# A change to a kernel

A Trainium2 kernel in raw Bass. Each change is traced through the code before it is run; then its result is given, and at the end why.

## The inputs

From the reference program:

~~~python
kernel_name = 'mk_perceiver_d2_seqx_r4_be23e5'
~~~

The reference program's inputs, by name, type and shape:

~~~text
x: float32 [32, 32, 256]
ctx_1024: float32 [32, 257, 256]
L0_xattn_w_q: float32 [256, 256]
L0_xattn_w_k: float32 [256, 256]
L0_xattn_w_v: float32 [256, 256]
L0_xattn_w_o: float32 [256, 256]
L0_xattn_b_o: float32 [256]
L0_attn_norm_w: float32 [256]
L0_attn_W_in: float32 [1024, 256]
L0_attn_conv_w: float32 [512, 1, 4]
L0_attn_conv_b: float32 [512]
L0_attn_W_x: float32 [192, 512]
L0_attn_W_dt: float32 [512, 64]
L0_attn_b_dt: float32 [512]
L0_attn_A_log: float32 [512, 64]
L0_attn_Dp: float32 [512]
L0_attn_W_out: float32 [256, 512]
L0_ffn_g1: float32 [256]
L0_ffn_g2: float32 [256]
L0_ffn_Wq: float32 [256, 256]
L0_ffn_Wkc: float32 [64, 256]
L0_ffn_Wvc: float32 [64, 256]
L0_ffn_Wo: float32 [256, 256]
L0_ffn_Wr: float32 [8, 256]
L0_ffn_expert_bias: float32 [8]
L0_ffn_sW1: float32 [256, 256]
L0_ffn_sW2: float32 [256, 256]
L0_ffn_sW3: float32 [256, 256]
L0_ffn_eW1: float32 [8, 256, 256]
L0_ffn_eW2: float32 [8, 256, 256]
L0_ffn_eW3: float32 [8, 256, 256]
L1_attn_Wq: float32 [256, 256]
L1_attn_Wk: float32 [256, 256]
L1_attn_Wv: float32 [256, 256]
L1_attn_conv_q: float32 [256, 4]
L1_attn_conv_k: float32 [256, 4]
L1_attn_conv_v: float32 [256, 4]
L1_attn_W_init: float32 [1, 16, 16, 16]
L1_attn_ln_gamma: float32 [16]
L1_attn_ln_beta: float32 [16]
L1_attn_Wg: float32 [256, 256]
L1_attn_Wo: float32 [256, 256]
L1_ffn_gate_w: float32 [256, 8]
L1_ffn_gate_b: float32 [8]
L1_ffn_w1: float32 [8, 256, 512]
L1_ffn_b1: float32 [8, 512]
L1_ffn_w2: float32 [8, 512, 256]
L1_ffn_b2: float32 [8, 256]
~~~

## The kernel

This version passes the check below. Parts that the changes do not touch are left out, as marked.

~~~python
from contextlib import ExitStack
import concourse.bass as bass
import numpy as np
from concourse import mybir
ALU = mybir.AluOpType
ACT = mybir.ActivationFunctionType
AX = mybir.AxisListType
F32 = mybir.dt.float32
BF16 = mybir.dt.bfloat16
U32 = mybir.dt.uint32
P = 128
B = 32
L = 32
T = B * L
D = 256
DC = D // P
HALF = 512
NH = T // HALF
TT = T // P
SK = 257
XH = 16
DK = D // XH
HPC = P // DK
DI = 512
IC = DI // P
NS = 64
# ... lines 27 to 30 left out
NORMS = [(0, "xn", 2), (1, "mn", 2), (1, "mr", 0), (2, "fn", 2), (2, "fr", 0), (2, "f2", 0), (3, "dn", 2),
         (4, "tn", 2), (5, "gn", 2)]
DENSE = [(0, "xq", 4, 0, 4), (0, "xw", 4, 0, 0), (1, "mi", 8, 0, 8), (1, "mo", 4, 0, 0),
# ... lines 34 to 41 stand in the diff
         + [(1, "once_3", "m_ea", 1), (1, "once_4", "m_eat", 1), (1, "once_5", "m_eaev", 1)]
         + [(stage, f"turn_{n}", name, events) for n, (name, events, later) in enumerate(TURNS)
            for stage, name, events in ((1, name, events), (4, later, 0))]
         + [(2, f"slot_wt{j}", f"fe_wt{j}", 32 * (E // 2 + j)) for j in range(2)]
         + [(3, f"slot_ctx{j}", f"d_ctx{j}", 16 * (TT // 2)) for j in range(2)]
         + [(3, "tile_qblk", "d_ms", TT), (3, "tile_norm", "d_tm", TT), (3, "tile_rec", "d_add", TT)]
         + [(3, "once_3", "d_m2", 1), (3, "once_4", "d_bb", 1), (3, "once_5", "d_tsq", 1)]
# ... lines 49 to 55 stand in the diff
        self.nc, self.ctx, self.made, self.base = nc, ctx, {}, {}
        self.count = {}
        for stage, n, means in NORMS:
            if stage >= first:
                for kind, events in (("in", 1), ("mean", means), ("xc", means), ("sq", NH), ("var", NH), ("sd", NH), ("rec", NH), ("bc", NH),
                                     ("out", NH if means else NH * DC)):
                    self.add(f"{n}_{kind}", f"norm_{kind}", events)
        for stage, n, groups, a, d in DENSE:
            if stage >= first:
                for kind, events in (("mm", groups), ("ev_a", a), ("ev_d", d)):
                    self.add(f"{n}_{kind}", f"dense_{kind}", events)
# ... lines 67 to 78 left out
    def at(self, name, n):
        return self[name], self.base.get(name, (name, 0))[1] + n
class Chain:
    def __init__(self, eng, sem):
        self.eng, self.sem, self.n = eng, sem, 0
    def link(self, ins):
        self.n += 1
        ins.then_inc(self.sem, 1)
        self.eng.wait_ge(self.sem, self.n)
# ... lines 88 to 92 left out
def build(nc, A, out, first=0, last=5):
    ctx = ExitStack()
    with ctx:
        S = Sems(nc, ctx, first)
        ar = ctx.enter_context(nc.sbuf_tensor("arena", [P, 51 * 1024], F32))
        ps = ctx.enter_context(nc.psum_tensor("ps", [P, 8, HALF], F32))
        dist = nc.dram_tensor("dist", (3, T, 87), F32, kind="Internal").ap()
        def view(off, *shape):
            n = int(np.prod(shape))
            v = ar[:, off:off + n]
            if len(shape) == 1:
                return v
            names = "abcd"[:len(shape)]
            return v.rearrange(f"p ({' '.join(names)}) -> p {' '.join(names)}", **dict(zip(names, shape)))
        def bview(off, *shape):
            n = int(np.prod(shape))
            v = ar[:, off:off + (n + 1) // 2].bitcast(BF16)
            if len(shape) == 1:
                return v
            names = "abcd"[:len(shape)]
            return v.rearrange(f"p ({' '.join(names)}) -> p {' '.join(names)}", **dict(zip(names, shape)))
        K = 1024
        xT = view(0, DC, T)
        CONST = 44 * K
        EXTRA = 46 * K + 64
        ident = view(CONST, P)
# ... lines 119 to 124 left out
        U = [view(2 * K * n, DC, T) for n in range(23)]
# ... lines 126 to 128 left out
        def load(sp, name, *pairs, shared=None):
            if shared:
                S.add(name, shared, 16 * len(pairs))
            for dst, src in pairs:
                sp.dma_start(dst, src).then_inc(S[name], 16)
            dma_n[name] = 16 * len(pairs)
        def half(v, c, h):
            return v[:, c, h * HALF:(h + 1) * HALF]
# ... lines 137 to 148 left out
        def norm_pe(pe, name, src, sq, rms=False):
# ... lines 150 to 169 left out
        def norm_act(act, name, src, sq, eps_n, rms=False):
            for h in range(NH):
# ... lines 172 to 175 left out
                nc.scalar.activation(sq[:, :, h * HALF:(h + 1) * HALF], src[:, :, h * HALF:(h + 1) * HALF],
                                     ACT.Square).then_inc(S[f"{name}_sq"], 1)
            for h in range(NH):
                act.wait_ge(*S.at(f"{name}_var", h + 1))
                nc.scalar.activation(n_sd[:, 4 * h:4 * h + 4], ps[:, h, 4 * h:4 * h + 4], ACT.Sqrt,
                                     bias=eps[:, eps_n:eps_n + 1]).then_inc(S[f"{name}_sd"], 1)
        def norm_dve(ch, name, src, xc, dst, rms=False, gain=None):
            dve = ch.eng
            if not rms:
                for h in range(NH):
                    dve.wait_ge(*S.at(f"{name}_mean", h + 1))
                    sl = slice(h * HALF, (h + 1) * HALF)
                    nc.vector.tensor_tensor(xc[:, :, sl], src[:, :, sl],
                                            ps[:, h:h + 1, :].broadcast_to([P, DC, HALF]),
                                            ALU.subtract).then_inc(S[f"{name}_xc"], 1)
# ... lines 191 to 332 left out
        def x_act(act):
            act.wait_ge(*S.at("ld_const", dma_n["ld_const"]))
            norm_act(act, "xn", Xn, Xo, 0)
            def keys(b, j):
                act.wait_ge(*S.at("x_k", b + 1))
                nc.scalar.copy(x0["kT"][j], ps[:, 4:6, 0:SK]).then_inc(S["x_kev"], 1)
            def exps(b, j):
                act.wait_ge(*S.at("x_max", b + 1))
                for g in range(4):
                    nc.scalar.activation(x0["p"][j][:, g, :], ps[:, g, 0:SK], ACT.Exp,
                                         bias=x0["st"][j][:, 0, g:g + 1],
                                         accum_out=x0["st"][j][:, 1, g:g + 1]).then_inc(S["x_exp"], 1)
            def turned(b):
                act.wait_ge(*S.at("x_pt", 2 * b + 1))
                act.wait_ge(*S.at("x_or", b + 1))
                nc.scalar.copy(x0["pT"][:, 0, :], ps[:, 4, :]).then_inc(S["x_pt0ev"], 1)
# ... lines 349 to 362 left out
        def x_dve(ch):
# ... lines 364 to 419 left out
            for g in range(4):
                nc.vector.tensor_tensor(x0["spread"][:, g], x0["plast"][:, g, :].unsqueeze(2).broadcast_to([P, B, L]),
                                        x0["own"].unsqueeze(1).broadcast_to([P, B, L]), ALU.mult).then_inc(S["x_spread"], 1)
# ... lines 423 to 465 left out
            normed(B - 1, 1)
        m_xm = view(6 * K, IC, T)
        m_z = view(10 * K, IC, T)
# ... lines 469 to 475 stand in the diff
        m_wdt = view(23 * K + 512, DI)
        m_win = view(42 * K, DC, 2 * DI)
        SM = CONST + 512
        m_wout = view(SM, IC, D)
        m_a = view(SM + 1024, IC, NS)
        m_cw = view(SM + 1280, IC, KW)
        m_cb1, m_dp, m_nw = (view(SM + 1296 + 4 * n, IC) for n in range(3))
        m_diag = view(EXTRA, IC, KW, P)
        SEQS = 2
        PAIRS = B // SEQS
        GROUPS = 4
        GP = PAIRS // GROUPS
        TAIL = EXTRA + 2048
        m_C = view(TAIL, PAIRS * L * SEQS + 32)
        m_EA = view(TAIL + 1056, DI)
# ... lines 491 to 501 stand in the diff
        m_row = view(34 * K, 2, CH, DI)
        m_h = view(6 * K, 2, 2, 2, DI)
        m_xa = view(26 * K, 2, 2, 2, DI)
        YS = 16
        m_ys = view(30 * K, 2, DI)
        m_yt = view(18 * K, TT, DI)
        m_yg = view(22 * K, IC, T)
        STEPS = GROUPS * L
        SHARE = 256
# ... lines 511 to 515 left out
        m_pos = {x: k for k, x in enumerate(m_order)}
        m_used = {x: k + 1 for k, x in enumerate(x for x in m_order if x[0] != "l")}
        m_turn = {x[1]: k for k, x in enumerate(x for x in m_order if x[0] == "r")}
        m_rows = nc.dram_tensor("m_rows", (2, B, L, DI), F32, kind="Internal").ap()
        m_bd = nc.dram_tensor("m_bd", (B, L, NS), F32, kind="Internal").ap()
# ... lines 521 to 526 stand in the diff
            load(sp, "ld_m0", (m_cw, A["L0_attn_conv_w"]))
            load(sp, "ld_m", (m_cb1, A["L0_attn_conv_b"]), (m_dp, A["L0_attn_Dp"]),
                 (m_a, A["L0_attn_A_log"]), (m_wx, A["L0_attn_W_x"]), (m_wdt[0:64], A["L0_attn_W_dt"]),
                 (m_wout, A["L0_attn_W_out"]))
            with nc.allow_non_contiguous_dma(reason="the bias as one row"):
                load(sp, "ld_mb", (m_wdt[64:65].rearrange("p (c q) -> p c q", c=IC),
                                   A["L0_attn_b_dt"].rearrange("q c -> c q").unsqueeze(0)))
            def keep_b(h):
                sp.wait_ge(*S.at("m_bev", h + 1))
                sp.dma_start(m_bd[16 * h:16 * h + 16].rearrange("(q s) t n -> (s t) q n", s=4),
                             m_Btok[:, 4 * h:4 * h + 4]).then_inc(S[f"m_st{h}"], 16)
            def keep_row(ty, q):
                if ty == 0 and q % 2:
# ... lines 540 to 548 stand in the diff
                    sp.wait_ge(*S.at("m_blk0", 2))
                if c >= 2:
                    sp.wait_ge(*S.at("m_fill", m_pos["d1", CH * (c - 2) + CH - 1] + 1))
                for s in range(SEQS):
                    for ty in range(2):
                        src = m_rows[ty, 8 * g:8 * g + 8, CH * k:CH * k + CH].rearrange("(j s) t d -> s j (t d)", s=SEQS)[s]
                        sp.dma_start(strided(m_row[:, buf].rearrange("p t d -> p (t d)"), 2 * ty + s),
                                     src).then_inc(S[f"m_row{buf}"], 16)
                    src = m_bd[8 * g:8 * g + 8, CH * k:CH * k + CH].rearrange("(j s) t n -> s j t n", s=SEQS)[s]
                    dst = strided(m_blk[:, buf, :, s, :], 2 + s)
                    sp.dma_start(dst, src).then_inc(S[f"m_blk{buf + 1}"], 16)
# ... lines 560 to 595 left out
        def bank_of(h, i):
            return 4 * h + (i + 3) % 4
        def m_pe(pe):
# ... lines 599 to 602 left out
            dense_pe(pe, "mi", [(P, [(m_win[:, k, m * P:(m + 1) * P], half(U[2], k, h)) for k in range(DC)])
                                for h in range(NH) for m in range(IC)], "d" * 8, list(range(8)))
            def product(bank, rows, pairs, done):
                for k, (lhsT, rhs) in enumerate(pairs):
# ... lines 607 to 669 stand in the diff
            pe.wait_ge(*S.at("m_selok", 1))
            def room(x):
                k = m_pos[x]
                if k >= 3:
                    gone = m_order[k - 3]
                    if gone[0] == "l":
                        pe.wait_ge(*S.at("m_lus", m_turn[gone[1]] + 1))
# ... lines 677 to 679 left out
            def spread(bank, weights, n, u, start=True):
                for jj in range(2):
                    r = slice(32 * (2 * u + jj), 32 * (2 * u + jj) + 32)
                    mm = nc.tensor.matmul(ps[:, bank + jj, :], weights[r], m_row[r, n // CH % 2, n % CH, :],
                                          start=start, stop=True)
                mm.then_inc(S["m_fill"], 1)
            sel = m_sel.rearrange("p s n -> p (s n)")
            def rates(n):
                arrived(n)
# ... lines 689 to 697 stand in the diff
                spread(room((f"d{u}", n)), m_blk[:, n // CH % 2, n % CH].rearrange("p s n -> p (s n)"), n, u)
            came = set()
            def arrived(n):
# ... lines 701 to 739 left out
            for h in range(NH):
                pe.wait_ge(*S.at("m_gate", 2 * h + 2))
                for m in range(DC):
                    product(2 * h + m, P, [(m_wout[:, k, m * P:(m + 1) * P], half(m_yg, k, h)) for k in range(IC)],
                            "mo_mm")
        def m_act(act):
            act.wait_ge(*S.at("ld_m0", dma_n["ld_m0"]))
            for c in range(IC):
                for j in range(KW):
                    nc.scalar.activation(m_diag[:, c, j, :], ident, ACT.Copy,
                                         scale=m_cw[:, c, j:j + 1]).then_inc(S["m_taps"], 1)
            norm_act(act, "mn", U[1], U[2], 0)
            act.wait_ge(*S.at("mn_out", 2))
# ... lines 753 to 777 stand in the diff
                    nc.scalar.activation(m_delta[:, q, :], ps[:, bank_of(h, i), :], ACT.Relu).then_inc(S["md_ev"], 1)
# ... lines 779 to 797 stand in the diff
                nc.scalar.activation(m_xa[:, 0, n % 2], m_xa[:, 0, n % 2], ACT.Exp, scale=-1.0).then_inc(S["m_dec"], 1)
            def decay_log(n):
                act.wait_ge(*S.at("m_fill", m_pos["l", n] + 1))
                if n >= 2:
                    act.wait_ge(*S.at("m_use", m_used["d1", n - 2]))
                bank = ring(m_pos["l", n])
                nc.scalar.activation(m_xa[:, 1, n % 2], ps[:, bank:bank + 2, :], ACT.Exp).then_inc(S["m_lus"], 1)
                act.wait_ge(*S.at("m_lus", m_turn[n] + 1))
                nc.scalar.activation(m_xa[:, 1, n % 2], m_xa[:, 1, n % 2], ACT.Exp, scale=-1.0).then_inc(S["m_dec"], 1)
            def keep(v):
# ... lines 808 to 810 left out
                nc.scalar.copy(m_ys[:, v % 2], ps[:, 6 + v % 2, :]).then_inc(S["m_yev"], 1)
            decay(1)
            decay_log(1)
            for n in range(STEPS):
                if rated(n + 2):
                    decay(n + 2)
                    decay_log(n + 2)
# ... lines 818 to 825 stand in the diff
            signal("mr_in")
            dve.wait_ge(*S.at("ld_m1", dma_n["ld_m1"]))
            norm_dve(ch, "mr", None, U[1], U[2], rms=True, gain=m_nw)
            signal("m_xused")
            for g in range(8):
                dve.wait_ge(*S.at("mi_mm", g + 1))
                nc.vector.tensor_copy(half(m_xm, g % IC, g // IC), ps[:, g, :]).then_inc(S["mi_ev_d"], 1)
            two = view(CONST + 1856, SEQS)
            ch.link(nc.vector.tensor_reduce(two, ident.rearrange("p (j r) -> p r j", r=32)[:, 0:SEQS, :], AX.X, ALU.add))
            for z in range(SEQS):
# ... lines 836 to 854 stand in the diff
            def rate(n):
                bank = ring(m_pos["r", n])
                dve.wait_ge(*S.at("m_fill", m_pos["r", n] + 1))
                if n >= 2:
                    dve.wait_ge(*S.at("m_use", m_used["d0", n - 2]))
                nc.vector.tensor_tensor(m_xa[:, 0, n % 2], m_EA.unsqueeze(1).broadcast_to([P, 2, DI]),
                                        ps[:, bank:bank + 2, :], ALU.mult).then_inc(S["m_use"], 1)
            def carry(n):
                own = slice(2 * DI - SHARE, 2 * DI)
                dve.wait_ge(*S.at("m_dec", 2 * m_turn[n] + 1))
                dve.wait_ge(*S.at("m_use", m_used["d0", n - 1]))
                x = flat(m_xa[:, 0, n % 2])[:, own]
                ch.link(nc.vector.tensor_tensor(x, x, flat(m_h[:, 0, (n - 1) % 2])[:, own], ALU.mult))
            def state(n, u):
                x = f"d{u}", n
                bank = ring(m_pos[x])
# ... lines 871 to 873 left out
                if n % L == 0:
                    nc.vector.tensor_copy(m_h[:, u, n % 2], ps[:, bank:bank + 2, :]).then_inc(S["m_use"], 1)
# ... lines 876 to 879 left out
            dve.wait_ge(*S.at("m_eaev", 1))
# ... lines 881 to 888 left out
            for h in range(NH):
                for c in range(IC):
                    dve.wait_ge(*S.at("m_yT", IC * h + c + 1))
                    nc.vector.scalar_tensor_tensor(out=half(m_yg, c, h), in0=half(m_u, c, h),
# ... lines 893 to 895 left out
            for g in range(4):
                m, h = g % 2, g // 2
                dve.wait_ge(*S.at("mo_mm", g + 1))
# ... lines 899 to 904 stand in the diff
            nc.gpsimd.tensor_tensor(xT, xT, U[1], ALU.add).then_inc(S["m_res"], 1)
            nc.gpsimd.memset(m_row.rearrange("p b t d -> p (b t d)"), 0.0).then_inc(S["m_blk0"], 1)
            pool.wait_ge(*S.at("mr_out", 4))
# ... lines 908 to 914 stand in the diff
                                            ALU.add).then_inc(S["m_delta"], 1)
            def carry(n, u):
                own = slice(0, 2 * DI if u else 2 * DI - SHARE)
                pool.wait_ge(*S.at("m_dec", 2 * m_turn[n] + u + 1))
                pool.wait_ge(*S.at("m_use", m_used[f"d{u}", n - 1]))
                x = m_xa[:, u, n % 2].rearrange("p j d -> p (j d)")[:, own]
                nc.gpsimd.tensor_tensor(x, x, m_h[:, u, (n - 1) % 2].rearrange("p j d -> p (j d)")[:, own],
# ... lines 922 to 926 left out
            def both(v, cp, h):
                return v[:, 2 * cp:2 * cp + 2, h * HALF:(h + 1) * HALF]
            for h in range(NH):
                pool.wait_ge(*S.at("my_ev", IC * (h + 1)))
                for cp in range(2):
                    nc.gpsimd.tensor_tensor(both(m_yg, cp, h), both(m_yg, cp, h), both(m_z, cp, h),
                                            ALU.mult).then_inc(S["m_gate"], 1)
# ... lines 934 to 957 left out
        def route_dve(ch, n, R, renorm):
# ... lines 959 to 966 left out
            v.tensor_tensor(R["lg"], R["lg"], over_e(R["s"][:, 0, :]), ALU.subtract).then_inc(S[n + "_sub"], 1)
# ... lines 968 to 978 left out
            if renorm:
                v.tensor_tensor(R["s"][:, 1, :], R["m8"][:, :, 1], R["m8"][:, :, 0], ALU.subtract).then_inc(S[n + "_d"], 1)
# ... lines 981 to 1051 left out
        def f_pe(pe):
# ... lines 1053 to 1104 left out
            def up(v, h, j, e):
                for f in range(2):
                    for part in range(2):
                        if not isinstance(v, int) or v or f:
                            pe.wait_ge(*S.at(("fe_sa", "fe_sb")[part], 2 * v + f))
# ... lines 1110 to 1143 left out
        def f_act(act):
# ... lines 1145 to 1151 left out
            for t in range(TT + 1):
                if t < TT:
                    act.wait_ge(*S.at("f_max", t + 1))
                    for hd in range(4):
                        nc.scalar.activation(f_S[t % 2][:, hd, :], f_S[t % 2][:, hd, :], ACT.Exp,
                                             bias=f_st[t % 2][:, 0, hd:hd + 1],
                                             accum_out=f_st[t % 2][:, 1, hd:hd + 1]).then_inc(S["f_exp"], 1)
                if t >= 1:
# ... lines 1160 to 1162 left out
                    nc.scalar.copy(f_pT[(t - 1) % 2], ps[:, 4 + (t - 1) % 2, :]).then_inc(S["f_ptev"], 1)
# ... lines 1164 to 1166 left out
            def gate(r, f):
# ... lines 1168 to 1170 left out
                nc.scalar.activation(f_sa[:, f, :], ps[:, 4, :], ACT.Silu).then_inc(S["fe_sa"], 1)
# ... lines 1172 to 1176 left out
        def f_dve(ch):
# ... lines 1178 to 1216 left out
            def product(v, r, h, f, e):
                dve.wait_ge(*S.at("fe_sa", r + 1))
                dve.wait_ge(*S.at("fe_ab", 2 * r + 2))
                nc.vector.tensor_tensor(f_sb, f_sa[:, f, :], ps[:, 5, :], ALU.mult).then_inc(S["fe_sb"], 1)
                dve.wait_ge(*S.at("fe_sb", r + 1))
                if not isinstance(v, int) or v >= 2:
                    dve.wait_ge(*S.at("fe_w2", v - 1))
                if e:
                    dve.wait_ge(*S.at("fe_c", v - 1))
                    ins = nc.vector.tensor_tensor(f_h[h][:, f, :], f_sb, ps[:, 6 + h, :], ALU.mult)
                else:
                    ins = nc.vector.tensor_copy(f_h[h][:, f, :], f_sb)
                ins.then_inc(S["fe_h"], 1)
                dve.wait_ge(*S.at("fe_h", r + 1))
# ... lines 1231 to 1263 left out
        WW = W + 1
        SLOTS = L + SEG - 1
# ... lines 1266 to 1277 left out
        d_least = view(12776, SLOTS, WW)
# ... lines 1279 to 1310 left out
        def d_pe(pe):
            norm_pe(pe, "dn", xT, U[2])
            def tile(g):
# ... lines 1314 to 1319 left out
                for k in range(DC):
                    for bi in range(SL):
                        own = slice(bi * SK, (bi + 1) * SK)
# ... lines 1323 to 1325 left out
                for k in range(DC):
                    for bi in range(SL):
                        own = slice(bi * SK, (bi + 1) * SK)
# ... lines 1329 to 1343 left out
            for n in range(SLOTS):
# ... lines 1345 to 1352 left out
                nc.tensor.transpose(ps[0:W, e % 4, :].bitcast(BF16)[:, o * PB:o * PB + PB],
                                    d_V[0:PB, s, 1:WW], identb[0:PB, 0:PB]).then_inc(S["d_vT"], 1)
            def turn(g):
# ... lines 1356 to 1360 left out
                mm.then_inc(S["d_tr"], 1)
# ... lines 1362 to 1379 left out
        def d_act(act):
            def squares(g):
                nc.scalar.activation(d_sq[g], d_ctx[g], ACT.Square).then_inc(S["d_sq"], 1)
            def centred(h):
                act.wait_ge(*S.at("dn_xc", h + 1))
                nc.scalar.activation(U[2][:, :, h * HALF:(h + 1) * HALF], U[1][:, :, h * HALF:(h + 1) * HALF],
                                     ACT.Square).then_inc(S["dn_sq"], 1)
            def deviation(h):
                act.wait_ge(*S.at("dn_var", h + 1))
                nc.scalar.activation(n_sd[:, 4 * h:4 * h + 4], ps[:, h, 4 * h:4 * h + 4], ACT.Sqrt,
                                     bias=eps[:, 0:1]).then_inc(S["dn_sd"], 1)
# ... lines 1391 to 1405 left out
            nc.scalar.activation(U[2], U[1], ACT.Square).then_inc(S["d_tsq"], 1)
# ... lines 1407 to 1411 left out
            for s in range(SLOTS):
                act.wait_ge(*S.at("d_fwd", max(3 * s, 1)))
                nc.scalar.copy(d_least[lane(1), s, 0:1], d_R[lane(0), s, W:WW]).then_inc(S["d_least"], 1)
            def turned(first, n):
                lo, (e, _) = SLOTS - first - n, turned_to(first)
                act.wait_ge(*S.at("d_vT", first + n))
# ... lines 1418 to 1420 left out
            for n in range(SLOTS - 1):
                act.wait_ge(*S.at("d_v", n + 1))
                for k in range(SEG - 1):
                    nc.scalar.copy(d_E[lane(k), 0:1], d_V[lane(k + 1), SLOTS - 1 - n, W:WW]).then_inc(S["d_choice"], 1)
# ... lines 1425 to 1427 left out
            for g in range(TT):
                act.wait_ge(*S.at("d_exp", g + 1))
                if g >= 2:
                    act.wait_ge(*S.at("d_tr", g - 1))
                nc.scalar.copy(d_tm[g % 2], ps[:, 4 + g % 2, 0:D]).then_inc(S["d_tm"], 1)
# ... lines 1433 to 1436 left out
        def d_dve(ch):
# ... lines 1438 to 1447 left out
            for g in range(TT):
                dve.wait_ge(*S.at("d_ab", g + 1))
                own = d_bb[:, g:g + 1]
# ... lines 1451 to 1473 left out
            for s in range(SLOTS):
                prev = R[:, s]
                nc.vector.tensor_tensor(least[:, s, 1:WW], prev[:, 1:WW], prev[:, 0:W], ALU.min).then_inc(S["d_fwd"], 1)
                nc.vector.tensor_copy(d_least[lane(2), s, 0:1], d_R[lane(1), s, W:WW]).then_inc(S["d_fwd"], 1)
                dve.wait_ge(*S.at("d_fwd", 3 * s + 2))
                dve.wait_ge(*S.at("d_least", s + 1))
# ... lines 1480 to 1482 left out
            own = slice(1, WW)
# ... lines 1484 to 1495 left out
            for n in range(SLOTS):
                s = SLOTS - 1 - n
                if n:
                    dve.wait_ge(*S.at("d_choice", 2 * n))
# ... lines 1500 to 1504 left out
                nc.vector.tensor_tensor(VD, V_[:, s].unsqueeze(1).broadcast_to([PB, 2, WW]),
                                        d_F[0:PB, 0:2, 2 + s * WW:2 + s * WW + WW], ALU.mult).then_inc(S["d_bw"], 1)
                dve.wait_ge(*S.at("d_bw", 2 * n + 1))
                nc.vector.tensor_tensor(E_[:, 1:WW], VD[:, 0, 1:WW], VD[:, 1, 0:W], ALU.add).then_inc(S["d_bw"], 1)
                dve.wait_ge(*S.at("d_bw", 2 * n + 2))
            for g in range(TT):
                dve.wait_ge(*S.at("d_tr", g + 1))
# ... lines 1512 to 1524 left out
        t_sq = [U[9], U[10]]
# ... lines 1526 to 1528 left out
        t_qm = [view(26 * K + 2048 * j, DC, HPC, P) for j in range(2)]
# ... lines 1530 to 1544 left out
        def t_pe(pe):
# ... lines 1546 to 1551 left out
            for n in range(4):
                pe.wait_ge(*S.at("t_sq", n + 1))
# ... lines 1554 to 1620 left out
        def t_act(act):
# ... lines 1622 to 1647 left out
            def squares(h):
                act.wait_ge(*S.at("t_cen", h + 1))
                own = slice(TT // NH * h, TT // NH * (h + 1))
                nc.scalar.activation(t_osq[:, own, :], t_o[:, own, :], ACT.Square).then_inc(S["t_osq"], 1)
            def deviation(h):
                act.wait_ge(*S.at("t_var", h + 1))
                nc.scalar.activation(t_st[:, 1, h * TG:(h + 1) * TG], t_st[:, 0, h * TG:(h + 1) * TG], ACT.Sqrt,
                                     bias=eps[:, 0:1], scale=1.0 / DK).then_inc(S["t_sd"], 1)
# ... lines 1656 to 1663 left out
        def t_dve(ch):
# ... lines 1665 to 1668 left out
            for n in range(6):
# ... lines 1670 to 1675 left out
                for s in range(1, KW):
                    ins = v.scalar_tensor_tensor(out=y3[:, :, s:], in0=x3[:, :, :L - s],
# ... lines 1678 to 1689 left out
                v.tensor_tensor(x, x, ps[:, g % 4, :], ALU.mult).then_inc(S["t_qk"], 1)
# ... lines 1691 to 1712 left out
                v.tensor_reduce(stat(0, h), heads(t_osq, h), AX.X, ALU.add).then_inc(S["t_var"], 1)
# ... lines 1714 to 1823 left out
        def g_act(act):
            norm_act(act, "gn", U[1], U[2], 0)
            route_act(act, "gr", f_R, False)
            def relu(r, f, j):
# ... lines 1828 to 1830 left out
                nc.scalar.activation(g_sa[:, f % 2, :], ps[:, 4 + f % 2, :], ACT.Relu,
                                     bias=g_b1[j][:, f:f + 1]).then_inc(S["ge_sa"], 1)
            def first(h):
                for f in range(FC):
                    act.wait_ge(*S.at("ge_a", FC * h + f + 1))
                    nc.scalar.activation(g_h[h][:, f, :], ps[:, 4 + f % 2, :], ACT.Relu,
                                         bias=g_b1[0][:, f:f + 1]).then_inc(S["ge_sa"], 1)
# ... lines 1838 to 1850 left out
        def g_dve(ch):
# ... lines 1852 to 1858 left out
            def product(v, h):
                dve.wait_ge(*S.at("ge_c", v + 1))
                if not isinstance(v, int) or v >= 2:
                    dve.wait_ge(*S.at("ge_w2", v - 1))
                for f in range(FC):
                    dve.wait_ge(*S.at("ge_sa", 4 * v + f + 1))
                    nc.vector.tensor_tensor(g_h[h][:, f, :], g_sa[:, f % 2, :], ps[:, 6 + h, :],
                                            ALU.mult).then_inc(S["ge_h"], 1)
# ... lines 1867 to 1889 left out
        def _(sp):
# ... lines 1891 to 1897 left out
        def _(dve):
# ... lines 1899 to 1906 left out
        def _(act):
# ... lines 1908 to 1910 left out
        def _(pool):
# ... lines 1912 to 1914 left out
        def _(pe):
# ... lines 1916 to 1923 left out
def constants():
    def split(v):
        parts = []
        for _ in range(3):
# ... lines 1928 to 2021 left out
~~~

## The check

Each version is built for the chip and then run in the instruction-level simulator with its race detector on. The run must end, and the outputs must be finite and agree with the reference within bounds. A version can fail by a data race, a semaphore race, a deadlock, NaN or inf, wrong values, a read of memory that it has not written, or a refusal by the build. The simulator fills memory that was never written with NaN and refuses most reads of bytes that still belong to an earlier tile.

## Change 1, to the kernel above

~~~diff
--- before.py
+++ after.py
@@ -34,8 +34,8 @@
          (2, "fq", 6, 0, 6), (2, "fw", 4, 0, 0), (4, "tp", 16, 16, 0), (4, "to", 4, 0, 0)]
 TURNS = [("m_fill", 504, "t_cen"), ("m_use", 380, "t_conv"), ("m_y", 128, "t_gate"), ("m_yev", 8, "t_mask"),
          ("m_dec", 248, "t_nrm"), ("m_kept", 248, "t_oev"), ("m_delta", 8, "t_om"), ("m_dudone", 8, "t_osq"),
-         ("m_dtev", 2, "t_qk"), ("m_cev", 4, "t_qm"), ("m_bev", 2, "t_rn"), ("m_dtmm", 2, "t_s"), ("m_cmm", 2, "t_sd"),
-         ("m_bmm", 2, "t_silu"), ("m_log", 2, "t_sq"), ("m_e", 2, "t_var"), ("m_gate", 4, "t_vev")]
+         ("m_dtev", 4, "t_qk"), ("m_cev", 4, "t_qm"), ("m_bev", 2, "t_rn"), ("m_dtmm", 2, "t_s"), ("m_cmm", 2, "t_sd"),
+         ("m_bmm", 2, "t_silu"), ("m_quad", 10, "t_sq"), ("m_e", 2, "t_var"), ("m_gate", 4, "t_vev")]
 SHARED = ([(0, f"slot_ctx{j}", f"x_ctx{j}", 16 * (B // 2)) for j in range(2)]
          + [(0, "tile_qblk", "x_qblk", DC * B), (0, "tile_norm", "x_norm", B), (0, "tile_rec", "x_rec", B)]
          + [(0, "once_1", "x_vl", 1), (0, "once_2", "x_vlast", 1)]
@@ -49,7 +49,7 @@
          + [(4, "once_1", "t_ss", 1), (4, "once_2", "t_root", 1), (4, "once_3", "t_oT", NH), (4, "once_4", "t_ln", NH)]
          + [(5, f"slot_wt{j}", f"ge_wt{j}", 48 * (E // 2)) for j in range(2)]
          + [(stage, f"both_{n}", name, events) for n, (name, events, later) in enumerate(
-             (("m_lus", 124, "d_vT"), ("m_ln", 4, "d_choice"), ("m_alt", 1, "d_bw"), ("m_alev", 1, "d_least")))
+             (("m_lus", 124, "d_vT"), ("m_sqd", 10, "d_tr"), ("m_ln", 4, "d_choice"), ("m_alt", 1, "d_bw"), ("m_alev", 1, "d_least")))
             for stage, name, events in ((1, name, events), (3, later, 0))])
 class Sems:
     def __init__(self, nc, ctx, first):
@@ -469,7 +469,6 @@
         m_u = view(14 * K, IC, T)
         m_dt = view(24 * K, T)
         m_delta = view(18 * K, TT, DI)
-        m_du = view(22 * K, TT, DI)
         m_e = view(26 * K, TT, DI)
         m_p = view(30 * K, TT, DI)
         m_wx = view(22 * K, IC, 5 * 64)
@@ -491,11 +490,17 @@
         m_sel = view(TAIL + 1568, SEQS, NS)
         m_a2 = view(TAIL + 1696, IC, SEQS, NS)
         m_Btok = view(TAIL + 2208, TT, NS)
-        m_id2 = view(TAIL + 2720, SEQS, NS)
+        m_id2 = bview(TAIL + 2720, SEQS, NS)
         m_tiny = view(TAIL + 2848, 1)
         m_back = view(TAIL + 2849, P // 16, 16)
-        m_al = view(EXTRA, DI)
+        m_al = [bview(TAIL + 1696, DI), bview(TAIL + 1952, DI), bview(SM + 1024, DI)]
+        m_left = view(TAIL + 2208, DI)
+        m_bias = view(TAIL + 2977, 5)
+        m_Bc = view(25 * K, T)
+        m_du = [view(EXTRA, 4, DI)[:, q] for q in range(4)] + [view(24 * K, 4, DI)[:, q] for q in range(4)]
         FRONT = 30
+        def m_sq(h, k):
+            return view((6 if h else 10) * K + 2048 * (k % 2), 4, DI)
         CH = 8
         NCH = L // CH
         m_blk = view(2 * K, 2, CH, SEQS, NS)
@@ -521,6 +526,10 @@
         m_yd = nc.dram_tensor("m_yd", (B, L // 16, 16, DI), F32, kind="Internal").ap()
         def strided(v, r):
             return v[r:P:32]
+        LOG1P_SCALE = 0.00203021383 ** 0.1
+        LOG1P = [(-re * LOG1P_SCALE, (im * LOG1P_SCALE) ** 2) for re, im in (
+            (2.3041420588, 0.5214615327), (1.7060648596, 1.3893640062), (0.7111556945, 1.7900149820),
+            (-0.3419611065, 1.5858499846), (-1.0774359515, 0.8404294442))]
         def m_load(sp):
             sp.wait_ge(*S.at("mn_in", 1))
             load(sp, "ld_m1", (m_nw[:, 0:DC], A["L0_attn_norm_w"]), (m_win, A["L0_attn_W_in"]))
@@ -540,9 +549,9 @@
                     sp.wait_ge(*S.at("m_ln", q // 2 + 1))
                 else:
                     sp.wait_ge(*S.at(("m_delta", "m_dudone")[ty], q + 1))
-                src = m_du if ty else m_p if q % 2 else m_delta
+                src = m_du[q] if ty else (m_p if q % 2 else m_delta)[:, q, :]
                 sp.dma_start(m_rows[ty, 4 * q:4 * q + 4].rearrange("s t d -> (s t) d"),
-                             src[:, q, :]).then_inc(S[f"m_st{q // 4}"], 16)
+                             src).then_inc(S[f"m_st{q // 4}"], 16)
             def chunk(c):
                 g, k, buf = c // NCH, c % NCH, c % 2
                 if c == 0:
@@ -607,63 +616,83 @@
                     mm = nc.tensor.matmul(ps[0:rows, bank, :], lhsT, rhs, start=(k == 0), stop=(k == len(pairs) - 1))
                 mm.then_inc(S[done], 1)
             pe.wait_ge(*S.at("m_taps", IC * KW))
-            for h in range(NH):
+            def conv(h):
                 for c in range(IC):
                     g = IC * h + c
                     pe.wait_ge(*S.at("mi_ev_d", g + 1))
+                    if g == 6:
+                        pe.wait_ge(*S.at("m_eaev", 1))
+                    if g == 7:
+                        pe.wait_ge(*S.at("m_alev", 1))
                     x3 = half(m_xm, c, h).rearrange("p (b t) -> p b t", t=L)
                     y3 = ps[:, g, :].rearrange("p (b t) -> p b t", t=L)
                     for s in range(KW):
                         mm = nc.tensor.matmul(y3[:, :, s:], m_diag[:, c, KW - 1 - s, :], x3[:, :, :L - s],
                                               start=(s == 0), stop=(s == KW - 1), skip_group_check=True)
                     mm.then_inc(S["mc_mm"], 1)
+            def steps_and_b(h):
                 pe.wait_ge(*S.at("ld_m", dma_n["ld_m"]))
                 pe.wait_ge(*S.at("mc_ev_a", IC * h + IC))
-                product(IC * h, 64, [(m_wx[:, k, 0:64], half(m_u, k, h)) for k in range(IC)], "m_dtmm")
-                product(IC * h + 1, P, [(m_wx[:, k, 192:320], half(m_u, k, h)) for k in range(IC)], "m_cmm")
+                product(IC * h, P, [(m_wx[:, k, 0:P], half(m_u, k, h)) for k in range(IC)], "m_dtmm")
+            def spread_c(h, bank):
+                product(bank, P, [(m_wx[:, k, 192:320], half(m_u, k, h)) for k in range(IC)], "m_cmm")
+            def step_sizes(h):
+                pe.wait_ge(*S.at("m_dtev", 2 * h + 1))
+                pe.wait_ge(*S.at("ld_mb", 16))
+                pe.wait_ge(*S.at("m_zero", 8))
                 for i in range(4):
                     q = 4 * h + i
-                    for k in range(IC):
-                        mm = nc.tensor.matmul(ps[:, IC * h + 2, i * NS:(i + 1) * NS], m_u[:, k, q * P:(q + 1) * P],
-                                              m_wx[:, k, 64:128], start=(k == 0), stop=(k == IC - 1))
-                mm.then_inc(S["m_bmm"], 1)
-                pe.wait_ge(*S.at("m_dtev", h + 1))
-                pe.wait_ge(*S.at("ld_mb", 16))
-                pe.wait_ge(*S.at("m_zero", 3))
-                for i in range(4):
-                    q = 4 * h + i
-                    if i == 2:
-                        pe.wait_ge(*S.at("m_cev", 2 * h + 2))
-                    if i == 3:
-                        pe.wait_ge(*S.at("m_bev", h + 1))
+                    if i == 1:
+                        pe.wait_ge(*S.at("m_dtev", 2 * h + 2))
                     nc.tensor.matmul(ps[:, bank_of(h, i), :], m_dt[0:65, q * P:(q + 1) * P], m_wdt[0:65],
                                      start=True, stop=True).then_inc(S["md_mm"], 1)
-            for h in range(NH):
+            def u_by_token(h):
                 for i in range(4):
                     q = 4 * h + i
                     pe.wait_ge(*S.at("md_ev", 2 * q + 2))
                     for c in range(IC):
                         mm = nc.tensor.transpose(ps[:, bank_of(h, i), c * P:(c + 1) * P], m_u[:, c, q * P:(q + 1) * P], ident)
                     mm.then_inc(S["mu_mm"], 1)
-            for h in range(NH):
-                for i in range(4):
-                    if h == 0:
-                        pe.wait_ge(*S.at("m_dudone", i + 1))
-                    else:
-                        pe.wait_ge(*S.at("mz_ev", i + 1))
-                    product(bank_of(0, i), P, [(m_win[:, k, (IC + i) * P:(IC + i + 1) * P], half(U[2], k, h))
-                                               for k in range(DC)], "mz_mm")
+            conv(0)
+            steps_and_b(0)
             pe.wait_ge(*S.at("m_ea", 1))
-            pe.wait_ge(*S.at("mz_ev", 5))
+            pe.wait_ge(*S.at("mi_ev_d", 8))
             for c in range(IC):
-                mm = nc.tensor.transpose(ps[:, 3, c * P:(c + 1) * P], m_a2[:, c].rearrange("p s n -> p (s n)"), ident)
+                mm = nc.tensor.transpose(ps[:, 6, c * P:(c + 1) * P], m_a2[:, c].rearrange("p s n -> p (s n)"), ident)
             mm.then_inc(S["m_eat"], 1)
-            pe.wait_ge(*S.at("mz_ev", 8))
             for c in range(IC):
                 for jj in range(2):
-                    mm = nc.tensor.matmul(ps[NS * jj:NS * jj + NS, 2, c * P:(c + 1) * P], m_a[:, c, :], ident,
+                    mm = nc.tensor.matmul(ps[NS * jj:NS * jj + NS, 7, c * P:(c + 1) * P], m_a[:, c, :], ident,
                                           start=True, stop=True)
             mm.then_inc(S["m_alt"], 1)
+            step_sizes(0)
+            conv(1)
+            u_by_token(0)
+            steps_and_b(1)
+            step_sizes(1)
+            for h in range(NH):
+                pe.wait_ge(*S.at("m_dudone", h + 1))
+                spread_c(h, bank_of(0, h))
+            pe.wait_ge(*S.at("m_dudone", 3))
+            pe.wait_ge(*S.at("m_dtev", 4))
+            for h in range(NH):
+                for q in range(4 * h, 4 * h + 4):
+                    mm = nc.tensor.transpose(ps[:, bank_of(0, 2), q * NS:(q + 1) * NS], m_Bc[NS:P, q * P:(q + 1) * P],
+                                             ident[NS:P, NS:P])
+                mm.then_inc(S["m_bmm"], 1)
+            u_by_token(1)
+            for n in range(8):
+                if n == 0:
+                    pe.wait_ge(*S.at("m_dudone", 4))
+                elif n < 3:
+                    pe.wait_ge(*S.at("m_cev", 2 * n))
+                elif n == 3:
+                    pe.wait_ge(*S.at("m_bev", 2))
+                else:
+                    pe.wait_ge(*S.at("mz_ev", n - 3))
+                product(bank_of(0, (n + 3) % 4), P, [(m_win[:, k, (IC + n % 4) * P:(IC + n % 4 + 1) * P], half(U[2], k, n // 4))
+                                                     for k in range(DC)], "mz_mm")
+            pe.wait_ge(*S.at("mz_ev", 8))
             pe.wait_ge(*S.at("m_dudone", TT))
             pe.wait_ge(*S.at("m_eaev", 1))
             pe.wait_ge(*S.at("m_alev", 1))
@@ -689,9 +718,11 @@
                 spread(room(("r", n)), sel, n, 0)
             def logs(n):
                 bank = room(("l", n))
-                for jj in range(2):
-                    r = slice(NS * jj, NS * jj + NS)
-                    nc.tensor.matmul(ps[:, bank + jj, :], m_id2[r].rearrange("p s n -> p (s n)"), m_al[r], start=True, stop=False)
+                for part in range(3):
+                    for jj in range(2):
+                        r = slice(NS * jj, NS * jj + NS)
+                        nc.tensor.matmul(ps[:, bank + jj, :], m_id2[r].rearrange("p s n -> p (s n)"), m_al[part][r],
+                                         start=(part == 0), stop=False)
                 spread(bank, sel, n, 1, start=False)
             def drive(n, u):
                 arrived(n)
@@ -753,25 +784,17 @@
             norm_act(act, "mr", U[1], U[2], 1, rms=True)
             act.wait_ge(*S.at("ld_m", dma_n["ld_m"]))
             nc.scalar.activation(m_a2, m_a.unsqueeze(2).broadcast_to([P, IC, SEQS, NS]), ACT.Exp).then_inc(S["m_ea"], 1)
-            act.wait_ge(*S.at("m_zero", 3))
-            for h in range(NH):
-                for c in range(IC):
-                    g = IC * h + c
-                    act.wait_ge(*S.at("mc_mm", g + 1))
-                    nc.scalar.activation(half(m_u, c, h), ps[:, g, :], ACT.Silu,
-                                         bias=m_cb1[:, c:c + 1]).then_inc(S["mc_ev_a"], 1)
+            def convolved(h, c):
+                g = IC * h + c
+                act.wait_ge(*S.at("mc_mm", g + 1))
+                nc.scalar.activation(half(m_u, c, h), ps[:, g, :], ACT.Silu,
+                                     bias=m_cb1[:, c:c + 1]).then_inc(S["mc_ev_a"], 1)
+            def steps_and_b(h):
+                own = slice(h * HALF, (h + 1) * HALF)
                 act.wait_ge(*S.at("m_dtmm", h + 1))
-                nc.scalar.copy(m_dt[0:64, h * HALF:(h + 1) * HALF], ps[0:64, IC * h, :]).then_inc(S["m_dtev"], 1)
-                act.wait_ge(*S.at("m_cmm", h + 1))
-                per = PAIRS // NH
-                for s in range(SEQS):
-                    r = slice(NS * s, NS * s + NS)
-                    nc.scalar.copy(m_C[r, FRONT + h * per * L * SEQS:FRONT + (h + 1) * per * L * SEQS]
-                                   .rearrange("p (j t s) -> p j t s", t=L, s=SEQS)[:, :, :, s],
-                                   ps[r, IC * h + 1, :].rearrange("p (j s t) -> p j s t", s=SEQS, t=L)[:, :, s, :]).then_inc(S["m_cev"], 1)
-                act.wait_ge(*S.at("m_bmm", h + 1))
-                nc.scalar.copy(m_Btok[:, 4 * h:4 * h + 4].rearrange("p q n -> p (q n)"),
-                               ps[:, IC * h + 2, 0:4 * NS]).then_inc(S["m_bev"], 1)
+                nc.scalar.copy(m_dt[0:64, own], ps[0:64, IC * h, :]).then_inc(S["m_dtev"], 1)
+                nc.scalar.copy(m_Bc[NS:P, own], ps[NS:P, IC * h, :]).then_inc(S["m_dtev"], 1)
+            def parts(h):
                 for i in range(4):
                     q = 4 * h + i
                     act.wait_ge(*S.at("md_mm", q + 1))
@@ -779,19 +802,60 @@
                     nc.scalar.activation(m_e[:, q, :], ps[:, bank_of(h, i), :], ACT.Abs).then_inc(S["md_ev"], 1)
                 act.wait_ge(*S.at("md_ev", 8 * h + 8))
                 nc.scalar.activation(m_e[:, 4 * h:4 * h + 4], m_e[:, 4 * h:4 * h + 4], ACT.Exp, scale=-1.0).then_inc(S["m_e"], 1)
+                act.wait_ge(*S.at("m_e", h + 1))
+            def square(h, k):
+                if k >= 2:
+                    act.wait_ge(*S.at("m_quad", 5 * h + k - 1))
+                nc.scalar.activation(m_sq(h, k), m_e[:, 4 * h:4 * h + 4], ACT.Square, scale=LOG1P_SCALE,
+                                     bias=m_bias[:, k:k + 1]).then_inc(S["m_sqd"], 1)
+            def spread_c(h):
+                act.wait_ge(*S.at("m_cmm", h + 1))
+                per = PAIRS // NH
+                for s in range(SEQS):
+                    r = slice(NS * s, NS * s + NS)
+                    nc.scalar.copy(m_C[r, FRONT + h * per * L * SEQS:FRONT + (h + 1) * per * L * SEQS]
+                                   .rearrange("p (j t s) -> p j t s", t=L, s=SEQS)[:, :, :, s],
+                                   ps[r, bank_of(0, h), :].rearrange("p (j s t) -> p j s t", s=SEQS, t=L)[:, :, s, :]).then_inc(S["m_cev"], 1)
+            def b_by_token(h):
+                act.wait_ge(*S.at("m_bmm", 2))
+                nc.scalar.copy(m_Btok[:, 4 * h:4 * h + 4].rearrange("p q n -> p (q n)"),
+                               ps[:, bank_of(0, 2), 4 * h * NS:4 * (h + 1) * NS]).then_inc(S["m_bev"], 1)
             def logged(h):
                 for q in (4 * h + 1, 4 * h + 3):
                     act.wait_ge(*S.at("m_delta", q + 1))
                     nc.scalar.activation(m_p[:, q, :], m_delta[:, q, :], ACT.Ln, bias=m_tiny[:, 0:1]).then_inc(S["m_ln"], 1)
+            act.wait_ge(*S.at("m_zero", 8))
+            for c in range(IC):
+                convolved(0, c)
+            steps_and_b(0)
+            act.wait_ge(*S.at("m_eat", 1))
+            nc.scalar.copy(m_EA, ps[:, 6, :]).then_inc(S["m_eaev"], 1)
+            parts(0)
+            square(0, 0)
+            square(0, 1)
+            convolved(1, 0)
+            square(0, 2)
+            for c in range(1, IC):
+                convolved(1, c)
+            square(0, 3)
+            square(0, 4)
+            steps_and_b(1)
+            parts(1)
+            square(1, 0)
+            square(1, 1)
+            spread_c(0)
+            square(1, 2)
+            spread_c(1)
+            act.wait_ge(*S.at("m_alev", 1))
+            b_by_token(0)
+            b_by_token(1)
+            square(1, 3)
+            square(1, 4)
             logged(0)
             for h in range(NH):
                 for i in range(4):
                     act.wait_ge(*S.at("mz_mm", 4 * h + i + 1))
-                    nc.scalar.activation(half(m_z, i, h), ps[:, bank_of(0, i), :], ACT.Silu).then_inc(S["mz_ev"], 1)
-            act.wait_ge(*S.at("m_eat", 1))
-            nc.scalar.copy(m_EA, ps[:, 3, :]).then_inc(S["m_eaev"], 1)
-            act.wait_ge(*S.at("m_alt", 1))
-            nc.scalar.copy(m_al, ps[:, 2, :]).then_inc(S["m_alev"], 1)
+                    nc.scalar.activation(half(m_z, i, h), ps[:, bank_of(0, (i + 3) % 4), :], ACT.Silu).then_inc(S["mz_ev"], 1)
             logged(1)
             def decay(n):
                 act.wait_ge(*S.at("m_use", m_used["r", n]))
@@ -818,8 +882,6 @@
                 if n % YS == 1 and n > YS:
                     keep(n // YS - 1)
             keep(2 * GROUPS - 1)
-        LOG1P = (1.0, -0.49999982118, 0.33332559466, -0.24987269938, 0.19890744985, -0.16105680168,
-                 0.12418411672, -0.08244141191, 0.04147793353, -0.01340739243, 0.00203021383)
         def m_dve(ch):
             dve = ch.eng
             norm_dve(ch, "mn", xT, U[1], U[1])
@@ -836,19 +898,25 @@
                 ch.step(nc.vector.tensor_tensor(m_id2[:, z], ident[:, 0:NS], ident[:, NS:P], ALU.add))
             ch.link(nc.vector.tensor_copy(m_back, ident.rearrange("p (a b) -> p a b", b=16)[:, :, ::-1]))
             nc.vector.tensor_copy(m_sel, two.unsqueeze(2).broadcast_to([P, SEQS, NS])).then_inc(S["m_selok"], 1)
+            dve.wait_ge(*S.at("m_alt", 1))
+            ch.link(nc.vector.tensor_copy(m_al[0], ps[:, 7, :]))
+            ch.link(nc.vector.tensor_tensor(m_left, ps[:, 7, :], m_al[0], ALU.subtract))
+            ch.link(nc.vector.tensor_copy(m_al[1], m_left))
+            ch.link(nc.vector.tensor_tensor(m_left, m_left, m_al[1], ALU.subtract))
+            nc.vector.tensor_copy(m_al[2], m_left).then_inc(S["m_alev"], 1)
             for h in range(NH):
                 e, p = (v[:, 4 * h:4 * h + 4] for v in (m_e, m_p))
                 dve.wait_ge(*S.at("m_e", h + 1))
-                ch.link(nc.vector.tensor_scalar(p, e, LOG1P[-1], None, ALU.mult))
-                for k in range(len(LOG1P) - 2, 0, -1):
-                    ch.link(nc.vector.scalar_tensor_tensor(out=p, in0=p, scalar=LOG1P[k], in1=e,
-                                                           op0=ALU.add, op1=ALU.mult))
-                nc.vector.scalar_tensor_tensor(out=p, in0=p, scalar=LOG1P[0], in1=e,
-                                               op0=ALU.add, op1=ALU.mult).then_inc(S["m_log"], 1)
+                for k, (_, left) in enumerate(LOG1P):
+                    n = 5 * h + k + 1
+                    dve.wait_ge(*S.at("m_sqd", n))
+                    nc.vector.scalar_tensor_tensor(out=p, in0=m_sq(h, k), scalar=left, in1=p if k else e,
+                                                   op0=ALU.add, op1=ALU.mult).then_inc(S["m_quad"], 1)
+                    dve.wait_ge(*S.at("m_quad", n))
                 for q in range(4 * h, 4 * h + 4):
                     dve.wait_ge(*S.at("m_delta", q + 1))
                     dve.wait_ge(*S.at("mu_mm", q + 1))
-                    nc.vector.tensor_tensor(m_du[:, q, :], m_delta[:, q, :], ps[:, bank_of(h, q % 4), :],
+                    nc.vector.tensor_tensor(m_du[q], m_delta[:, q, :], ps[:, bank_of(h, q % 4), :],
                                             ALU.mult).then_inc(S["m_dudone"], 1)
             def flat(v):
                 return v.rearrange("p j d -> p (j d)")
@@ -899,6 +967,8 @@
                 ch.link(nc.vector.tensor_tensor(half(xT, m, h), half(xT, m, h), ps[:, g, :], ALU.add))
         def m_pool(pool):
             nc.gpsimd.memset(m_tiny, 1e-37).then_inc(S["m_zero"], 1)
+            for k, (bias, _) in enumerate(LOG1P):
+                nc.gpsimd.memset(m_bias[:, k:k + 1], bias).then_inc(S["m_zero"], 1)
             nc.gpsimd.memset(m_C, 0.0).then_inc(S["m_zero"], 1)
             nc.gpsimd.memset(m_dt, 1.0).then_inc(S["m_zero"], 1)
             pool.wait_ge(*S.at("mn_out", 2))
@@ -908,7 +978,7 @@
             pool.wait_ge(*S.at("m_res", 1))
             nc.gpsimd.memset(m_blk.rearrange("p b t s n -> p (b t s n)"), 0.0).then_inc(S["m_blk0"], 1)
             for h in range(NH):
-                pool.wait_ge(*S.at("m_log", h + 1))
+                pool.wait_ge(*S.at("m_quad", 5 * h + 5))
                 pool.wait_ge(*S.at("md_ev", 8 * h + 8))
                 for q in range(4 * h, 4 * h + 4):
                     nc.gpsimd.tensor_tensor(m_delta[:, q, :], m_delta[:, q, :], m_p[:, q, :],
~~~

### Trace

1. Hunks in order.
- `TURNS`: `m_dtev` 2 to 4; `m_log` replaced by `m_quad` (10).
- `SHARED`: new `m_sqd` (10), shared with `d_tr`.
- Views: `m_du` becomes eight slices at `EXTRA` and 24K; `m_id2`, `m_al[0..2]` bf16; new `m_left`, `m_bias`, `m_Bc`, `m_sq`.
- `LOG1P` as five quadratic factors; `keep_row` reads `m_du[q]`.
- `m_pe` reordered; A transposes to banks 6, 7; B transposes to `bank_of(0, 2)`; gate banks rotated; `logs` runs three bf16 parts.
- `m_act` reordered, with `square`, `spread_c`, `b_by_token`.
- `m_dve` splits bank 7 into `m_al`; product over `m_sq`.
- `m_pool`: five more `m_zero` memsets; waits `m_quad`.

2. Counts. `m_zero`: 1 + 5 + 1 + 1 = 8, both waits ask 8; its declaration is not printed. `m_dtev` 2 x 2 = 4, `m_sqd` 10, `m_quad` 10, `m_cev` 4, `m_bev` 2, `m_bmm` 2, `m_cmm` 2: all equal the tables.

3. Banks. `bank_of(0, i)` = 3, 0, 1, 2; `bank_of(1, i)` = 7, 4, 5, 6.
- `steps_and_b(0)` writes bank 0 after `mc_ev_a` 4, the Silu reads of banks 0 to 3.
- A transposes write 6 and 7 after `mi_ev_d` 8. `conv(1)` waits `m_eaev` at g = 6 and `m_alev` at g = 7, the readers of those banks.
- `step_sizes(0)`: i = 0 writes bank 3; i = 1 writes bank 0 after `m_dtev` 2, both copies out of bank 0. For h = 1: bank 7, then bank 4 after `m_dtev` 4.
- `u_by_token` waits `md_ev` 2q + 2, the Relu and Abs of that bank.
- `spread_c` writes 3 after `m_dudone` 1 (q0 read bank 3), 0 after `m_dudone` 2. B transposes write bank 1 after `m_dudone` 3, 8 x 64 = 512 columns; `b_by_token` waits `m_bmm` 2, so no read meets the second group.
- Gates: `bank_of(0, (n + 3) % 4)` = 2, 3, 0, 1 for n = 0..3, guarded by `m_dudone` 4, `m_cev` 2, `m_cev` 4, `m_bev` 2; n = 4..7 by `mz_ev` 1..4. ScalarE reads the same expression in i. Every reuse has its wait.

4. Does the wait graph cycle? ScalarE `square(0, 2)` needs `m_quad` 1; for it VectorE needs `m_alt` and `m_sqd` 1, all issued earlier. TensorE `u_by_token(0)` needs `parts(0)`, ahead in the ScalarE stream. `spread_c(0)` on ScalarE needs `m_dudone` 1, which needs `m_quad` 5 (squares already issued), `m_delta` and `mu_mm` 1. `spread_c(1)`, `b_by_token` need `m_dudone` 2 to 3 only. Gate n = 4 needs `mz_ev` 1, after `square(1, 4)` needing `m_quad` 8, which needs `m_sqd` 8, issued. Progress exists everywhere.

5. Overlaps near `TAIL` (EXTRA = 47168, TAIL = 49216 words).
- `m_al[0]`, `m_al[1]` cover +1696..2208, on `m_a2` (512 words). VectorE writes after `m_alt`, issued after the `m_a2` transposes; the Trainium skill, "PSUM — Partial Sum Buffer", states that matmuls complete in program order.
- `m_al[2]` covers the 256 words of `m_a`: TensorE reads end at `m_alt`; the Exp read is behind `m_ea`, which TensorE waited for.
- `m_left` lies on `m_Btok`; `act.wait_ge(*S.at("m_alev", 1))` precedes `b_by_token`.
- `m_bias` +2977..2982: `m_back` ends at 2849 + 128 = 2977; end 52198 words against 52224, 104 bytes spare.

6. `m_sq(h, k)`. h = 0 lies at 10K..14K, on `m_z`, whose Silu writes need `mz_mm` 1, behind `m_dudone` 4, issued after VectorE waited `m_quad` 5. h = 1 lies at 6K..10K, on `m_xm`; `square(1, 0)` follows waits on `mc_mm` 8. Slot reuse: k = 2 waits `m_quad` 5h + 1, the reader of k = 0; k = 4 waits 5h + 3, the reader of k = 2. `m_h` at 6K is written later by VectorE itself.

7. `m_Bc` at 25K..26K, rows 64..127: written by ScalarE, read by TensorE after `m_dtev` 4. It does not touch `m_dt` (24K..25K) or `m_e` (26K).

8. `m_du[0..3]` at `EXTRA`..+2048 words overlay `m_diag`, read by `conv(1)`. The write for q waits `mu_mm` q + 1; `u_by_token(0)` is issued after `conv(1)`, and matmul completion order covers those reads. The DMA read waits `m_dudone` q + 1.

9. `m_du[4..7]` = `view(24 * K, 4, DI)`: 4 x 512 = 2048 words, 24K..26K. q = 4 is 24K..24K+512, q = 5 up to 25K (both `m_dt`), q = 6, 7 are 25K..26K (`m_Bc`).
- `m_dt` is last read by `step_sizes(1)`, `m_Bc` by the B transposes; both precede `u_by_token(1)`, so `mu_mm` 5..8 covers them.
- The memset of `m_dt` is behind `m_zero` 8; the ScalarE writes behind `m_dtev` 4, which TensorE waited for.
- `m_wdt` ends at 23K + 1024 = 24K; `m_delta` spans 18K..22K. `m_xa` at 26K is clear of the new range. Later writers `m_yg` (22K..26K) come after the scan, whose chunk loads depend on the `m_st` stores; those lines are left out.

10. Values. The product is e times five ((s·e − re·s)² + (im·s)²): degree 11, leading s¹⁰ = 0.00203021, as the old polynomial. Root sum check: old ratio 0.0134074 / 0.00203021 = 6.6039; 2 x (2.30414 + 1.70606 + 0.71116 − 0.34196 − 1.07744) = 6.6039. Constant term: |roots|² = 5.5810, 4.8410, 3.7099, 2.6319, 1.8672, product 492.6, times 0.00203021 = 1.000. k = 0 uses `in1=e`, later trips `p`, each followed by a wait on `m_quad` n.

11. Row 64 of `m_dt` keeps its 1.0: the copy writes `m_dt[0:64]` only. `m_wx[:, k, 0:P]` gives dt in rows 0..63 and B (columns 64..127) in rows 64..127; transposing gives token by NS, the old `m_Btok` layout.

12. Legality. The B transpose takes input and `ident[NS:P, NS:P]` both from partition 64, fp32, output 128 x 64 in one row tile. Earlier full-row writes to bank 1 are fenced by `m_dudone` 3. `logs` writes row tiles 0 and 64 into banks `bank` and `bank + 1`, distinct; bf16 by bf16 with fp32 output, `start` only on part 0, then the fp32 `spread` accumulates from 32-row tiles into the same banks right after. The old code had that 64-row then 32-row sequence with one part; the Trainium skill does not say whether a bf16 and fp32 mix in one group is refused. `m_left` takes one PSUM input. The bf16 `m_id2` add of 0 and 1 is exact; the three-part split keeps 24 bits. Whether the builder objects to a bf16 add output is not printed.

13. Bank 6 (ScalarE) and bank 7 (VectorE, TensorE) are different banks; the `m_EA` copy waits `m_eat`, after all bank 6 writes. `convolved(1, c)` reads banks 4..7 after each `mc_mm`.

14. Weighing. No printed line gives a certain fault. The riskiest new access is the VectorE write of `m_du[6]`, `m_du[7]` over `m_Bc` and `m_du[0..3]` over `m_diag`, closed by `dve.wait_ge(*S.at("mu_mm", q + 1))` together with matmul order. Residual risks are a refusal of the new bf16 operands and the unprinted `m_zero` declaration. The forecast is a pass.

Verdict before the run: it passes the check (chance of passing: 66 in 100).

### Result

The version passed the check. It also gave the right result on a Trainium2 chip.

## Why change 1 passed

A near version failed with a data race:

~~~text
PsumBankConflict: PSUM bank conflict (core 0): Activation READ(ps) and the earlier PE WRITE(ps) both use PSUM bank 1, partitions 0-31, and nothing orders them: the earlier instruction is PE instruction #1496 and engine Activation is only synchronized with PE instructions through #1492.
Prior Instruction I-7156 :  PE Matmult out=[dt.float32@ps_set+960:[[4096, 128], [1, 64]]] in=[dt.float32@arena_set+3387456:[[52224, 64], [1, 64]], dt.float32@arena_set+3368832:[[52224, 64], [1, 128]]] start_tensor_calc=True stop_tensor_calc=True is_transpose=True tile_size=(64, 128) tile_position=(64, 0)  update:S[turn_13]++1
[cut]
~~~

From that version to this one:

~~~diff
--- before.py
+++ after.py
@@ -818,5 +818,5 @@
                                    ps[r, bank_of(0, h), :].rearrange("p (j s t) -> p j s t", s=SEQS, t=L)[:, :, s, :]).then_inc(S["m_cev"], 1)
             def b_by_token(h):
-                act.wait_ge(*S.at("m_bmm", h + 1))
+                act.wait_ge(*S.at("m_bmm", 2))
                 nc.scalar.copy(m_Btok[:, 4 * h:4 * h + 4].rearrange("p q n -> p (q n)"),
                                ps[:, bank_of(0, 2), 4 * h * NS:4 * (h + 1) * NS]).then_inc(S["m_bev"], 1)
~~~

The place most open to a fault is PSUM bank 1, `bank_of(0, 2)`, where the change packs all eight B transposes: q = 0..7, 64 columns each, 512 in all. TensorE increments `m_bmm` once after q = 3 and once after q = 7. `b_by_token(0)` reads only columns 0..255, so by address it needs just the first group.

The deciding rule is per bank. The Trainium skill, "PSUM — Partial Sum Buffer", states that two engines on one bank and quadrant collide even at disjoint columns. `act.wait_ge(*S.at("m_bmm", 2))` keeps it: both copies start after the eighth transpose completes. The next write to bank 1, gate n = 3, waits `m_bev` 2.

The near version waited `m_bmm` h + 1, which is 1 for h = 0. Its message names bank 1, ScalarE synchronized through PE #1492 and an unordered write at #1496, four later, the size of the second group. The write is a transpose at `ps_set+960` = 512 + 7 x 64, so q = 7, with `update:S[turn_13]++1`; `m_bmm` is entry 13 of `TURNS`. The cut message does not print the read; it is the h = 0 copy, since for h = 1 both versions wait for 2. Message and skill page agree. The near version on a chip: not run.

The trace in hindsight. Step 3 decided it: "`b_by_token` waits `m_bmm` 2, so no read meets the second group" is the line that the near version lacked.

Step 12's "The old code had that 64-row then 32-row sequence with one part" is true of the row tiles; the old part was fp32.

Settled by the result: the bf16 operands, the mixed bf16 and fp32 group and the `m_zero` count of 8 were accepted. Step 2 (`m_zero` declaration), step 9 (`m_yg` after the `m_st` stores) and step 12 (builder behaviour) rested on left-out lines.

To carry over. When a change packs several TensorE groups into one PSUM bank and quadrant, check that each ScalarE or VectorE read there is ordered after the last write that can be in flight there, not only after the group whose columns it reads.
